# A change to a kernel

A Trainium2 kernel in raw Bass. Each change is traced through the code before it is run; then its result is given, and at the end why.

## The inputs

From the reference program:

~~~python
kernel_name = 'mk_flamingo_gated_d1_seqx_r4_f6b77b'
~~~

The reference program's inputs, by name, type and shape:

~~~text
x: float32 [8, 256, 512]
ctx_2048: float32 [8, 256, 512]
mask_SxS2_bc0: bool [256, 256]
mask_BxS2_bk0: bool [8, 256]
g_xattn: float32 [1]
g_ffn: float32 [1]
L0_xattn_Wq: float32 [512, 512]
L0_xattn_bq: float32 [512]
L0_xattn_Wk: float32 [128, 512]
L0_xattn_bk: float32 [128]
L0_xattn_Wv: float32 [128, 512]
L0_xattn_bv: float32 [128]
L0_xattn_Wo: float32 [512, 512]
L0_xattn_bo: float32 [512]
L0_ffn_gate: float32 [8, 512]
L0_ffn_expert_bias: float32 [8]
L0_ffn_w1: float32 [8, 256, 512]
L0_ffn_w2: float32 [8, 512, 256]
L0_ffn_w3: float32 [8, 256, 512]
L0_ffn_shared_w1: float32 [256, 512]
L0_ffn_shared_w2: float32 [512, 256]
L0_ffn_shared_w3: float32 [256, 512]
~~~

## The kernel

This version passes the check below. Parts that the changes do not touch are left out, as marked.

~~~python
from contextlib import ExitStack
import concourse.bass as bass
from concourse import mybir
ALU = mybir.AluOpType
ACT = mybir.ActivationFunctionType
AX_X = mybir.AxisListType.X
F32 = mybir.dt.float32
F32R = mybir.dt.float32r
BF16 = mybir.dt.bfloat16
U8 = mybir.dt.uint8
I32 = mybir.dt.int32
P = 128
B = 8
L = 256
D = 512
NT = L // P
DC = D // P
# ... lines 18 to 21 left out
CH = 4
E = 8
HID = 256
HC = HID // P
TILES = B * NT
UNITS = 32
LAG = 14
EPS = 1e-5
MASKED = -1e30
FLOOR = 1e25
ROW_PAD, ROW_MAX, STACK = 48, 65, 66
PREP = [(11, "T0"), (12, "T1"), (13, "K"), (14, "Q0"), (17, "Q1"), (20, "Q2"), (22, "Q3"), (25, "V0"), (26, "V1")]
# ... lines 34 to 41 left out
    at = (u, name)
    return b if at in MAXT else b - 1 if at in TAIL else b - 2 if at in TAIL2 else b + 1
def hold(eng, met, *waits):
    waits = [(s, n) for s, n in waits if not (isinstance(n, int) and n <= 0)]
    if all(isinstance(n, int) for _, n in waits):
        for s, n in waits:
            eng.wait_ge(s, n)
        return
    for _, n in waits:
        if not isinstance(n, int):
            eng.compute_val(n)
    eng.wait_ge(*met)
    for s, n in waits:
        eng.wait_ge(s, n)
def attention_phase(nc, y_d, xb_d, sc_d, gates, ident_b, w13, room, early, x, ctxT, bc_mask, bc_maskT, pad_mask, g_xattn, g_ffn, WqT, bq, WkT, bk, WvT, bv, WoT, bo,
          gateT, expert_bias, w13T, w2T, s1T, s2T, s3T, ident_in):
    probs, c_raw, q_sg = room
    w2, xb, y, sc_in, s_w2, s_tin, s_yw, s_xbw, s_scw = early
    with ExitStack() as ctx:
        def sb(name, shape, dt=F32):
            return ctx.enter_context(nc.sbuf_tensor(name, shape, dt))
        def sem(name):
            return ctx.enter_context(nc.semaphore(name))
# ... lines 65 to 67 left out
        k_d = dram("k_d", (B, G, HD + 1, 3, L))
        a_d = dram("a_d", (B, G, 32, CH * L))
        r_d = dram("r_d", (B, 2, G, 2 * L))
        def pair(name, cols):
            return sb(name + "_hi", [P, cols], F32R), sb(name + "_lo", [P, cols], F32R)
        Wq = pair("Wq", DC * D)
        Wk = sb("Wk", [P, DC * P])
        Wv = sb("Wv", [P, DC * P])
        Wo = pair("Wo", DC * D)
        S1 = pair("S1", DC * HID)
        S3 = pair("S3", DC * HID)
        S2 = pair("S2", HC * D)
        Gt = pair("Gt", DC * E)
        qst = sb("qst", [P, CH, 8, L], F32R)
        kst = sb("kst", [P, CH, 2, L], F32R)
        v_st = sb("v_st", [P, NT, G, 32])
        v_tmp = sb("v_tmp", [P, NT, P])
        a_sb = sb("a_sb", [P, 2, 2, L])
        a_dn = sb("a_dn", [P, DC, L])
        a_hi = sb("a_hi", [P, DC, L], F32R)
        a_lo = sb("a_lo", [P, DC, L], F32R)
        den = sb("den", [P, 64])
        rden = sb("rden", [P, 64])
        x_n = sb("x_n", [P, NT, D])
# ... lines 92 to 94 left out
        x2 = sb("x2", [P, NT, D])
        k_sg = q_sg[:, 1]
        s_g = sb("s_g", [P, HC, L])
        g_hi = sb("g_hi", [P, HC, L], F32R)
        g_lo = sb("g_lo", [P, HC, L], F32R)
        mneg = sb("mneg", [P, NT, L], BF16)
        mnegT = sb("mnegT", [P, NT, L], BF16)
        m_u8 = x2[:, 0, :].bitcast(U8)[:, 0:2 * NT * L].rearrange("p (w t k) -> p w t k", w=2, t=NT)
        row0 = x2[:, 0, :].bitcast(U8)[:, 2 * NT * L:2 * NT * L + L]
        unlike = x_bf[:, :, :, :].rearrange("p t c q -> p (t c q)")[:, 0:NT * L].rearrange("p (t k) -> p t k", t=NT)
        pad01 = x2[0:B, 1, 0:L]
        ones_b = sb("ones_b", [P, B], BF16)
        differs = sb("differs", [P, 1], BF16)
        general = sb("general", [B, 1], I32)
        same = sb("same", [B, 1])
        pad_u8 = x2[0:B, 1, L:2 * L].bitcast(U8)[:, 0:L]
        pad_f = g_hi[0:B, 0, :]
        ident = sb("ident", [P, P])
        bv_b = sb("bv_b", [P, P])
        tgbo = sb("tgbo", [P, D])
        bq_c = sb("bq_c", [P, CH])
        bk_c = sb("bk_c", [P, 1])
        eb_b = sb("eb_b", [P, E])
        mx = sb("mx", [P, 2, 65])
# ... lines 119 to 128 left out
        lg = sb("lg", [P, NT, E])
        eg = sb("eg", [P, NT, E])
        sg = sb("sg", [P, NT, E])
        sel = sb("sel", [P, NT, E])
        oh = sb("oh", [P, NT, E])
        cand = sb("cand", [P, NT, E])
        keep = sb("keep", [P, NT, E])
        sc = sb("sc", [P, NT, E])
        m1 = sb("m1", [P, NT])
        down = sb("down", [P, NT, E])
        ps1 = [ctx.enter_context(nc.psum_tensor(f"ps1_{i}", [P, 2, L], F32)) for i in range(2)]
# ... lines 140 to 145 stand in the diff
        s_whi = sem("s_whi")
        s_wlo = sem("s_wlo")
        s_prep = sem("s_prep")
        s_rows = sem("s_rows")
        s_cprep = sem("s_cprep")
        s_same = sem("s_same")
        s_count = sem("s_count")
        s_gate = sem("s_gate")
        s_padw = sem("s_padw")
# ... lines 155 to 157 left out
        s_ln1 = sem("s_ln1")
        s_rs1 = sem("s_rs1")
        s_xn1 = sem("s_xn1")
# ... lines 161 to 167 left out
        s_stk = [sem(f"s_stk{c}") for c in range(CH)]
# ... lines 169 to 193 left out
        s_rt = sem("s_rt")
        s_silu = sem("s_silu")
        s_act = sem("s_act")
        s_ghi = sem("s_ghi")
# ... lines 198 to 214 stand in the diff
            eng.wait_ge(s, n)
        N_PREP, N_0 = len(PREP), len(items(True, True, False, False))
        N_1, N_FULL = len(items(True, True, True, False)), len(items(True, True, True, True))
        N_7, N_8 = len(items(True, False, True, True)), len(items(False, False, True, True))
        assert N_FULL % 2 == 0
        BASE = N_PREP + N_0 + N_1
        def passes(eng, body, prepare):
            prepare(0, {name: k for k, (_, name) in enumerate(PREP)}, 0)
            body(0, True, True, False, False, N_PREP, N_PREP % 2)
            body(1, True, True, True, False, N_PREP + N_0, (N_PREP + N_0) % 2)
            with eng.Fori(2, B - 1) as i:
                body(i, True, True, True, True, i * N_FULL + (BASE - 2 * N_FULL), BASE % 2)
            n = BASE + N_FULL * (B - 3)
            body(B - 1, True, False, True, True, n, n % 2)
            n += N_7
            body(B, False, False, True, True, n, n % 2)
            n += N_8
            body(B + 1, False, False, False, True, n, n % 2)
        def numbered(attn, nxt, prev, old, base):
            order = items(attn, nxt, prev, old)
            idx = {name: base + k for k, (_, name) in enumerate(order)}
            par = {name: k for k, (_, name) in enumerate(order)}
            at = {u: [name for v, name in order if v == u] for u in range(UNITS)}
            return idx, par, at
        block = ctx.enter_context(nc.Block())
        @block.sync
        def _(sp):
            def f(ap):
                return ap.bitcast(F32)
            def load_weights(lot):
                for src, (_, dst) in zip(raws[lot], lots[lot]):
# ... lines 246 to 257 stand in the diff
                ready((s_thi, nb * NT), (s_xhi, nb * NT - 2 * NT))
                sp.dma_start(x_n[:, :, :], x[nb].rearrange("t p d -> p t d")).then_inc(s_x, 16)
            def load_context(nb):
                ready((s_vtmp, nb * NT))
                sp.dma_start(c_raw[:, :, :], ctxT[nb]).then_inc(s_c, 16)
            def store_k(nb, idx):
                ready((s_free, idx["K"] + 1))
# ... lines 265 to 267 left out
            def store_q(nb, c, idx):
                ready((s_free, idx[f"Q{c}"] + 1))
                sp.dma_start(q_d[nb, c, :, 0:2], f(q_sg[:, c % 2])).then_inc(s_qw[c % 2], 16)
                sp.dma_start(q_d[nb, c, :, 2], f(q_sg[:, c % 2, hi])).then_inc(s_qw[c % 2], 16)
            def load_stack(nb, c):
                ready((s_p2, nb * UNITS - UNITS + 8 * c + 8), (s_qw[c % 2], nb * 64 + 32 * (c // 2) + 32),
                      (s_kw, nb * 32 + 32))
                sp.dma_start(f(qst[0:ROW_PAD, c]), q_d[nb, c].rearrange("(s d) w q -> (d w) s q", d=HD))\
                  .then_inc(s_stk[c], 16)
                sp.dma_start(f(kst[0:ROW_PAD + 1, c]),
                             k_d[nb, 2 * c:2 * c + 2].rearrange("s d w q -> (d w) s q")[0:ROW_PAD + 1])\
                  .then_inc(s_stk[c], 16)
            def max_row(b, c, idx):
                ready((s_free, idx[f"MT{c}"] + 1))
                sp.dma_start(f(qst[ROW_MAX:ROW_MAX + 1, c]), f(mrow[:, c % 2, :])).then_inc(s_max, 16)
            def store_a(b, c):
                ready((s_aev, b * G + 2 * c + 2))
                sp.dma_start(a_d[b].rearrange("(w j) r (c q) -> (j r) w c q", w=2, c=CH)[:, :, c, :],
                             a_sb[:, c % 2]).then_inc(s_aw[c % 2], 16)
            def move_sums(b, c):
                ready((s_aev, b * G + 2 * c + 2), (s_rd, b * 2 + c // 2 - 1))
                for w in range(2):
                    row = 32 * c + 16 * w
                    sp.dma_start(den[row:row + 16, :], a_sb[HD:P:32, c % 2, w, :]).then_inc(s_den[c % 2], 16)
            def load_values(b, h):
                for i in range(2):
                    ready((s_aw[i], b * 32 + 16 * h + 16))
                ready((s_ln2, b * LN2))
                sp.dma_start(a_dn[:, 2 * h:2 * h + 2, :].rearrange("p c q -> p (c q)"),
                             a_d[b, :, 0:HD, 2 * L * h:2 * L * h + 2 * L]).then_inc(s_ar[h], 16)
            def store_r(b, h):
                ready((s_rd, b * 2 + h + 1))
                for i in range(2):
                    c = 2 * h + i
                    sp.dma_start(r_d[b, h, :, L * i:L * i + L], rden[32 * c:32 * c + 32, :]).then_inc(s_rw, 16)
            def load_r(b, h):
                ready((s_rw, b * 64 + 32 * h + 32), (s_ln2, b * LN2))
                sp.dma_start(f(a_lo[:, 2 * h:2 * h + 2, :].rearrange("p c q -> p (c q)")),
# ... lines 306 to 311 stand in the diff
                sp.dma_start(xb_d[bass.ds(b * NT, NT)].rearrange("t p n -> p t n"),
                             x_bf[:, :, :, :].rearrange("p t c q -> p t (c q)")).then_inc(s_xbw, 16)
            def store_scores(b):
                ready((s_rt, b * ROUTE + ROUTE))
                sp.dma_start(sc_d[bass.ds(b * NT, NT)].rearrange("t p e -> p t e"), sc[:, :, :]).then_inc(s_scw, 16)
            def store_y(b, t, idx):
                ready((s_free, idx[f"D{t}"] + 1))
                sp.dma_start(y_d[b * NT + t], x2[:, t, :]).then_inc(s_yw, 16)
            def first_tiles():
                for t in range(NT):
# ... lines 322 to 337 stand in the diff
                    if u == 0 and old and not prev:
                        first_tiles()
                    if u == 0 and nxt:
                        load_context(b + 1)
                    if u == 3 and nxt:
                        load_x(b + 1)
                    if u == 1 and prev:
                        max_row(b - 1, 3, idx)
                    if u == 3 and old:
# ... lines 347 to 352 stand in the diff
                        store_a(b - 1, c)
                    if u == 9 and attn:
                        max_row(b, 0, idx)
# ... lines 356 to 364 left out
                    if u == 14 and attn:
                        load_stack(b, 3)
# ... lines 367 to 374 left out
                    if nxt and u in (15, 18, 21, 23):
                        store_q(b + 1, {15: 0, 18: 1, 21: 2, 23: 3}[u], idx)
                    if nxt and u == 22:
                        load_stack(b + 1, 0)
# ... lines 379 to 383 left out
                    if u == 30 and nxt:
                        load_stack(b + 1, 1)
            passes(sp, body, prepare)
            for s, n in ((s_kw, 32 * B), (s_rw, 64 * B),
                         (s_qw[0], 64 * B), (s_qw[1], 64 * B), (s_aw[0], 32 * B), (s_aw[1], 32 * B)):
                sp.wait_ge(s, n)
# ... lines 390 to 396 stand in the diff
                pool.wait_ge(s_ln1, nb * LN + 4)
                if isinstance(nb, int) and nb == 0:
                    pool.wait_ge(s_prep, 1)
                pool.tensor_tensor(rs1[:, :], ve1[:, :], mhalf[:, :], ALU.pow).then_inc(s_rs1, 1)
# ... lines 401 to 403 left out
            def values(b, c, idx):
# ... lines 405 to 407 left out
                ready(*waits)
# ... lines 409 to 411 left out
            def normalise(b, h):
                pool.wait_ge(s_rr[h], b * 16 + 16)
                pool.wait_ge(s_ar[h], b * 16 + 16)
                half = a_dn[:, 2 * h:2 * h + 2, :]
                pool.tensor_tensor(half, half, a_lo[:, 2 * h:2 * h + 2, :].bitcast(F32), ALU.mult).then_inc(s_an, 1)
            def low_values(b, h):
                pool.wait_ge(s_ahi, b * 2 + h + 1)
                pool.tensor_tensor(a_lo[:, 2 * h:2 * h + 2, :], a_dn[:, 2 * h:2 * h + 2, :],
                                   a_hi[:, 2 * h:2 * h + 2, :].bitcast(F32), ALU.subtract).then_inc(s_alo, 1)
            def residual_bias(b):
                pool.wait_ge(s_xr, b * 16 + 16)
                if isinstance(b, int) and b == 0:
                    pool.wait_ge(s_cprep, 4)
                pool.tensor_tensor(x2[:, :, :], x2[:, :, :], tgbo[:, :].unsqueeze(1).broadcast_to([P, NT, D]), ALU.add)\
                    .then_inc(s_xrb, 1)
            def body(b, attn, nxt, prev, old, base, par0):
                idx, _, at = numbered(attn, nxt, prev, old, base)
# ... lines 429 to 443 left out
                    values(b + 1, 0, idx)
                if prev:
                    deviation2(b - 1, 0)
# ... lines 447 to 468 stand in the diff
            pool.wait_ge(s_w13, 16 * E)
            pool.wait_ge(s_pv, B * G)
            for e in range(E):
# ... lines 472 to 495 stand in the diff
                    t = int(name[1])
                    act.wait_ge(s_item, n + 1)
                    act.activation(x_hi[:, :, t * P:t * P + P], m[:, :].rearrange("p (c q) -> p c q", c=DC), ACT.Copy)\
                        .then_inc(s_thi, 1)
                elif name == "K":
                    act.wait_ge(s_item, n + 1)
                    wait(act, s_qw[1], b * 64)
                    act.activation(k_sg[:, hi, :], m[:, 0:L], ACT.Identity, bias=bk_c[:, 0:1]).then_inc(s_khi, 1)
                elif name[0] == "Q":
# ... lines 505 to 509 left out
                    act.activation(q_sg[:, c % 2, hi, :], m[:, 0:L], ACT.Identity, bias=bq_c[:, c:c + 1])\
# ... lines 511 to 518 left out
                elif name[0] == "H":
                    h = int(name[1])
                    act.wait_ge(s_item, n + 1)
                    act.activation(s_g[:, h, :], m[:, 0:L], ACT.Tanh, scale=0.5).then_inc(s_silu, 1)
            def exps(b, v):
                act.wait_ge(s_p2, b * UNITS + v + 1)
                wait(act, s_pv, b * G + (v - 8) // 4 + 1)
                act.activation(probs[:, v % 8, :], ps2[v % 2][:, :, :].rearrange("p h q -> p (h q)"), ACT.Exp,
                               scale=HD ** -0.5).then_inc(s_exp, 1)
            def values_out(b, g):
                act.wait_ge(s_pv, b * G + g + 1)
                wait(act, s_aw[(g // 2) % 2], b * 32 + 16 * (g // 4))
# ... lines 531 to 538 stand in the diff
                    for name in at[u]:
                        nb = batch_of(b, u, name)
                        item(name, nb, idx[name], (par0 + par[name]) % 2, idx)
                    if u in (16, 27) and prev:
                        h = u // 27
                        act.wait_ge(s_an, b * 2 - 2 + h + 1)
                        act.activation(a_hi[:, 2 * h:2 * h + 2, :], a_dn[:, 2 * h:2 * h + 2, :], ACT.Copy)\
                            .then_inc(s_ahi, 1)
                    if u == 7 and old:
                        act.wait_ge(s_free, idx["G"] + 1)
                        act.activation(eg[:, :, :], lg[:, :, :], ACT.Exp, scale=-1.0).then_inc(s_eg, 1)
                    if u in (5, 6) and old:
# ... lines 551 to 561 stand in the diff
                    w = v - 6
                    if w % 4 == 0 and (attn if w >= 0 else prev):
                        values_out(b if w >= 0 else b - 1, w % UNITS // 4)
            passes(act, body, prepare)
        @block.vector
        def _(dve):
            def stats1(nb, t):
                if t == 0:
# ... lines 570 to 576 stand in the diff
                    dve.wait_ge(s_ln1, nb * LN + 3)
                    dve.tensor_scalar(ve1[:, :], mv1[:, :, 1], EPS, None, ALU.add).then_inc(s_ln1, 1)
            def norm1(nb, t):
                dve.wait_ge(s_rs1, nb + 1)
                dve.tensor_scalar(x_n[:, t, :], x_n[:, t, :], mv1[:, t, 0:1], rs1[:, t:t + 1],
# ... lines 582 to 606 stand in the diff
                hold(dve, (s_const, 16 * N_CONST), (s_ln2, b * LN2 + 3 * t + 1))
                dve.bn_aggr(mv2[:, t, :], st2[:, t, :]).then_inc(s_ln2, 1)
                dve.wait_ge(s_ln2, b * LN2 + 3 * t + 2)
                dve.tensor_scalar(ve2[:, t:t + 1], mv2[:, t, 1:2], EPS, None, ALU.add).then_inc(s_ln2, 1)
            def norm2(b, t):
                dve.wait_ge(s_rs2, b * NT + t + 1)
                dve.tensor_scalar(x_n[:, t, :], x2[:, t, :], mv2[:, t, 0:1], rs2[:, t:t + 1],
                                  ALU.subtract, ALU.mult).then_inc(s_xn2, 1)
            def route(b, which):
                def best(dst):
                    return [lambda: dve.tensor_reduce(m1[:, :], sel[:, :, :], AX_X, ALU.max),
                            lambda: dve.tensor_tensor(oh[:, :, :], sel[:, :, :], spread(m1), ALU.is_ge),
                            lambda: dve.tensor_tensor(cand[:, :, :], oh[:, :, :], down[:, :, :], ALU.mult),
                            lambda: dve.tensor_reduce(m1[:, :], cand[:, :, :], AX_X, ALU.max),
                            lambda: dve.tensor_tensor(dst[:, :, :], down[:, :, :], spread(m1), ALU.is_equal)]
                def spread(v):
                    return v[:, :].unsqueeze(2).broadcast_to([P, NT, E])
                steps = [lambda: dve.tensor_scalar(eg[:, :, :], eg[:, :, :], 1.0, None, ALU.add),
                         lambda: dve.reciprocal(sg[:, :, :], eg[:, :, :]),
                         lambda: dve.tensor_tensor(sel[:, :, :], sg[:, :, :],
                                                   eb_b[:, :].unsqueeze(1).broadcast_to([P, NT, E]), ALU.add)]
                steps += best(keep)
                steps += [lambda: dve.scalar_tensor_tensor(sel[:, :, :], keep[:, :, :], MASKED, sel[:, :, :],
                                                           ALU.mult, ALU.add)]
                steps += best(oh)
                steps += [lambda: dve.tensor_tensor(keep[:, :, :], keep[:, :, :], oh[:, :, :], ALU.add),
                          lambda: dve.tensor_tensor(sc[:, :, :], keep[:, :, :], sg[:, :, :], ALU.mult)]
# ... lines 634 to 641 left out
            def item(name, b, n, par):
                m = psm[par]
# ... lines 644 to 648 left out
                elif name == "K":
                    dve.wait_ge(s_khi, b + 1)
                    dve.scalar_tensor_tensor(k_sg[:, lo, :], m[:, 0:L], bk_c[:, 0:1], k_sg[:, hi, :].bitcast(F32),
                                             ALU.add, ALU.subtract).then_inc(s_free, 1)
                elif name[0] == "Q":
                    dve.wait_ge(s_qhi, b * CH + k + 1)
                    dve.scalar_tensor_tensor(q_sg[:, k % 2, lo, :], m[:, 0:L], bq_c[:, k:k + 1],
                                             q_sg[:, k % 2, hi, :].bitcast(F32),
                                             ALU.add, ALU.subtract).then_inc(s_free, 1)
                elif name[0] == "V":
                    dve.wait_ge(s_item, n + 1)
                    wait(dve, s_vst, b * CH)
                    dve.tensor_tensor(v_tmp[:, k, :], m[:, 0:P], bv_b[:, :], ALU.add).then_inc(s_free, 1)
                    dve.sem_inc(s_vtmp, 1)
                elif name[:2] == "MT":
                    dve.wait_ge(s_item, n + 1)
                    wait(dve, s_max, b * 64 + 16 * (k - 1))
                    dve.tensor_scalar(mrow[:, k % 2, :], m[0:16, 0:P], -1.0, FLOOR, ALU.mult, ALU.min)\
                        .then_inc(s_free, 1)
                elif name[0] == "W":
                    dve.wait_ge(s_item, n + 1)
                    dve.wait_ge(s_xrb, b + 1)
                    dve.scalar_tensor_tensor(x2[:, k, :], m[:, :], gates[:, 0:1], x2[:, k, :],
                                             ALU.mult, ALU.add).then_inc(s_free, 1)
# ... lines 673 to 676 left out
                elif name[0] == "G":
                    dve.wait_ge(s_item, n + 1)
                    dve.tensor_copy(lg[:, :, :].rearrange("p t e -> p (t e)"), m[:, 0:NT * E]).then_inc(s_free, 1)
                elif name[0] == "H":
                    dve.wait_ge(s_silu, b * HC + k + 1)
                    dve.scalar_tensor_tensor(s_g[:, k, :], s_g[:, k, :], 1.0, m[:, 0:L], ALU.add, ALU.mult)\
                        .then_inc(s_act, 1)
                    dve.wait_ge(s_act, b * HC + k + 1)
                    dve.scalar_tensor_tensor(s_g[:, k, :], m[:, L:2 * L], 0.5, s_g[:, k, :], ALU.mult, ALU.mult)\
                        .then_inc(s_free, 1)
                elif name[0] == "D":
                    dve.wait_ge(s_item, n + 1)
                    dve.scalar_tensor_tensor(x2[:, k, :], m[:, :], gates[:, 1:2], x2[:, k, :],
                                             ALU.mult, ALU.add).then_inc(s_free, 1)
            def split_weight(lot, k):
                dve.wait_ge(s_whi, (N_W[lot - 1] if lot else 0) + k + 1)
# ... lines 693 to 702 stand in the diff
                    if attn:
                        g, w = u // 4, u % 4
                        c = g // 2
                        dve.wait_ge(s_p1, b * UNITS + u + 1)
# ... lines 707 to 714 stand in the diff
                        norm1(b + 1, u - 9)
                    if u in (4, 19) and prev:
                        h = u // 19
                        for i in range(2):
                            dve.wait_ge(s_den[i], b * 64 - 64 + 32 * h + 32)
                        wait(dve, s_rw, b * 64 - 128 + 32 * h + 32)
                        dve.reciprocal(rden[64 * h:64 * h + 64, :], den[64 * h:64 * h + 64, :]).then_inc(s_rd, 1)
                    if u in (6, 7) and old:
                        h = u - 6
                        dve.wait_ge(s_ghi, b * HC - 2 * HC + h + 1)
                        dve.tensor_tensor(g_lo[:, h, :], s_g[:, h, :], g_hi[:, h, :].bitcast(F32), ALU.subtract)\
                            .then_inc(s_glo, 1)
                    for name in at[u]:
                        nb = batch_of(b, u, name)
                        item(name, nb, idx[name], (par0 + par[name]) % 2)
# ... lines 730 to 738 left out
            passes(dve, body, prepare)
        @block.tensor
        def _(pe):
# ... lines 742 to 755 left out
            def item(name, b, n, par, idx):
                m = psm[par]
                wait(pe, s_free, n - 1)
                k = int(name[-1]) if name[-1].isdigit() else 0
                if name[0] in "TX":
                    if name[0] == "T":
                        pe.wait_ge(s_xn1, b * NT + k + 1)
                    else:
                        pe.wait_ge(s_xn2, b * NT + k + 1)
                    for c in range(DC):
                        last = pe.transpose(m[:, c * P:c * P + P], x_n[:, k, c * P:c * P + P], ident[:, :])
                elif name == "K":
                    pe.wait_ge(s_c, b * 16 + 16)
                    last = plain_mm(m[:, 0:L], [Wk[:, c * P:c * P + P] for c in range(DC)], [c_raw[:, c, :] for c in range(DC)])
# ... lines 770 to 772 left out
                elif name[0] == "Q":
                    pe.wait_ge(s_free, idx["T1"] + 1)
                    last = split_mm(m[:, 0:L], cols(Wq, D, k * P, k * P + P), toks(x_hi, x_lo, 0, L))
                elif name[:2] == "MT":
                    pe.wait_ge(s_mx, b * UNITS + 8 * k + 8)
                    last = pe.transpose(m[0:65, 0:P], mx[:, k % 2, :], ident[:, :])
# ... lines 779 to 785 stand in the diff
                    for t in range(NT):
                        last = split_mm(m[:, t * E:t * E + E], toks(x_hi, x_lo, t * P, t * P + P), cols(Gt, E, 0, E))
                elif name[0] == "H":
                    pe.wait_ge(s_free, idx["X1"] + 1)
                    for i, w in enumerate((S1, S3)):
                        last = split_mm(m[:, i * L:i * L + L], cols(w, HID, k * P, k * P + P), toks(x_hi, x_lo, 0, L))
                elif name[0] == "D":
                    pe.wait_ge(s_glo, b * HC + HC)
                    last = split_mm(m[:, :], toks(g_hi, g_lo, k * P, k * P + P, HC), cols(S2, D, 0, D, HC))
                last.then_inc(s_item, 1)
            def pass1(b, u, masked):
# ... lines 797 to 800 left out
                wait(pe, s_mx, b * UNITS + u - 1)
                o = ps1[u % 2]
                for i in range(2):
                    h = R * (g % 2) + 2 * hp + i
                    last = pe.matmul(o[:, i, :], qst[0:ROW_MAX, c, h, t * P:t * P + P], kst[0:ROW_MAX, c, g % 2, :],
                              start=(i == 0 or not masked), stop=not masked)
                if masked:
                    last = pe.matmul(o[:, :, :], ident_b[:, :], mneg[:, t:t + 1, :].broadcast_to([P, 2, L]),
                                     start=False, stop=True)
                last.then_inc(s_p1, 1)
            def pass2(b, v, masked):
                g, w = v // 4, v % 4
                c, hp, kc = g // 2, w // 2, w % 2
                if v % 8 == 0:
                    pe.wait_ge(s_max, (b * CH + c + 1) * 16)
                wait(pe, s_exp, b * UNITS + v - 1)
                h = R * (g % 2) + 2 * hp
                o = ps2[v % 2]
                if masked:
                    pe.matmul(o[:, :, :], ident_b[:, :], mnegT[:, kc:kc + 1, :].broadcast_to([P, 2, L]),
                              start=True, stop=False)
                pe.matmul(o[:, :, :], kst[0:STACK, c, g % 2, kc * P:kc * P + P], qst[0:STACK, c, h:h + 2, :],
                          start=not masked, stop=True).then_inc(s_p2, 1)
            def pv(b, g):
                pe.wait_ge(s_exp, b * UNITS + 4 * g + 4)
                if g % 2 == 0:
                    pe.wait_ge(s_vst, b * CH + g // 2 + 1)
                wait(pe, s_aev, b * G + g - 1)
                o = psa[g % 2]
                for kc in range(NT):
                    for j in range(R):
                        slot = (4 * g + 2 * (j // 2) + kc) % 8
                        last = pe.matmul(o[32 * j:32 * j + 32, 0:L], v_st[:, kc, g, :],
# ... lines 834 to 843 stand in the diff
            def program(masked):
# ... lines 845 to 850 stand in the diff
                            for name in at[u]:
                                if (name[:2] == "MT") == last:
                                    item(name, batch_of(b, u, name), idx[name], (par0 + par[name]) % 2, idx)
                        side(False)
                        v = u - LAG
                        if attn if v >= 0 else prev:
                            pass2(b if v >= 0 else b - 1, v % UNITS, masked)
                        w = v - 5
# ... lines 859 to 870 stand in the diff
LN = 4
LN2 = 6
ROUTE = 16
def expert_phase(nc, y_d, xb_d, sc_d, gates, ident_b, w13, early, out):
    LAG_T, LAG_D = 2, 3
    w2, xb, y, sc, s_w2, s_tin, s_yw, s_xbw, s_scw = early
    with ExitStack() as ctx:
        def sb(name, shape, dt=F32):
            return ctx.enter_context(nc.sbuf_tensor(name, shape, dt))
        def sem(name):
            return ctx.enter_context(nc.semaphore(name))
        up = sb("up", [P, 2, HID])
        hid = sb("hid", [P, 2, HID], BF16)
        hidT = sb("hidT", [P, 2, HC, P], BF16)
        res = sb("res", [P, 2, D])
        ps_h = [ctx.enter_context(nc.psum_tensor(f"ps_h{i}", [P, 2, HID], F32)) for i in range(4)]
        ps_t = [ctx.enter_context(nc.psum_tensor(f"ps_t{i}", [P, HC, P], BF16)) for i in range(2)]
        ps_o = [ctx.enter_context(nc.psum_tensor(f"ps_o{i}", [P, D], F32)) for i in range(2)]
# ... lines 889 to 896 left out
        def wait(eng, s, n):
            if isinstance(n, int) and n <= 0:
                return
            eng.wait_ge(s, n)
        K = 2 * E
        block = ctx.enter_context(nc.Block())
        def passes(eng, body):
            body(0, True, False)
            with eng.Fori(1, TILES // 2) as i:
                body(i, True, True)
            body(TILES // 2, False, True)
        @block.sync
        def _(sp):
            def load(i, t):
                wait(sp, s_up, i * K + t * E - E)
# ... lines 912 to 918 left out
            sp.wait_ge(s_yw, 32 * B)
            sp.wait_ge(s_xbw, 16 * B)
            sp.wait_ge(s_scw, 16 * B)
# ... lines 922 to 931 left out
        def _(pool):
            pool.wait_ge(s_w2, 16 * E)
        @block.tensor
        def _(pe):
            def products(i, k):
                t, e = k // E, k % E
                if e == 0:
                    pe.wait_ge(s_tin[t], i * 48 + 48)
                wait(pe, s_hid, i * K + k - 3)
# ... lines 941 to 944 left out
            def turn(i, k):
                pe.wait_ge(s_hid, i * K + k + 1)
                wait(pe, s_hTc, i * K + k - 1)
# ... lines 948 to 950 left out
            def down(i, k):
                t, e = k // E, k % E
                pe.wait_ge(s_hTc, i * K + k + 1)
                if isinstance(i, int) and i == 0 and k == 0:
                    pe.wait_ge(s_w2, 16 * E)
# ... lines 956 to 961 left out
            def body(i, this, last):
# ... lines 963 to 970 left out
        def _(act):
            def body(i, this, last):
                if not this:
                    return
                for k in range(K):
                    t, e = k // E, k % E
                    act.wait_ge(s_up, i * K + k + 1)
                    wait(act, s_hid, i * K + k - 1)
# ... lines 979 to 981 left out
        def _(dve):
            def gated(i, k):
                t, e = k // E, k % E
                dve.wait_ge(s_sl, i * K + k + 1)
                wait(dve, s_hT, i * K + k - 1)
                dve.scalar_tensor_tensor(hid[:, k % 2, :], ps_h[k % 4][:, 1, :], sc[:, t, e:e + 1], up[:, k % 2, :],
                                         ALU.mult, ALU.mult).then_inc(s_hid, 1)
            def turned(i, k):
                dve.wait_ge(s_hT, i * K + k + 1)
                wait(dve, s_dn, i * K + k - 1)
                dve.tensor_copy(hidT[:, k % 2], ps_t[k % 2][:, :, :]).then_inc(s_hTc, 1)
            def result(i, k):
                t = k // E
                dve.wait_ge(s_dn, i * K + k + 1)
                wait(dve, s_out[t], i * 16)
                dve.scalar_tensor_tensor(res[:, t, :], ps_o[t][:, :], gates[:, 1:2], y[:, t, :], ALU.mult, ALU.add)                   .then_inc(s_res, 1)
            def body(i, this, last):
# ... lines 999 to 1007 left out
def build(nc, x, ctxT, bc_mask, bc_maskT, pad_mask, g_xattn, g_ffn, WqT, bq, WkT, bk, WvT, bv, WoT, bo,
# ... lines 1009 to 1012 left out
    with ExitStack() as ctx:
        gates = ctx.enter_context(nc.sbuf_tensor("gates", [P, 2], F32))
        ident_b = ctx.enter_context(nc.sbuf_tensor("ident_b", [P, P], BF16))
        w13 = ctx.enter_context(nc.sbuf_tensor("w13", [P, E, DC, 2 * HID], BF16))
        probs = ctx.enter_context(nc.sbuf_tensor("probs", [P, 8, 2 * L], F32))
        c_raw = ctx.enter_context(nc.sbuf_tensor("c_raw", [P, DC, L], F32))
        q_sg = ctx.enter_context(nc.sbuf_tensor("q_sg", [P, 2, 2, L], F32R))
# ... lines 1020 to 1023 left out
        def sem(name):
            return ctx.enter_context(nc.semaphore(name))
# ... lines 1026 to 1032 left out
def kernel(**inputs):
# ... lines 1034 to 1043 left out
    w13 = np.concatenate([w1, w3], axis=1)
# ... lines 1045 to 1070 left out
~~~

## The check

Each version is built for the chip and then run in the instruction-level simulator with its race detector on. The run must end, and the outputs must be finite and agree with the reference within bounds. A version can fail by a data race, a semaphore race, a deadlock, NaN or inf, wrong values, a read of memory that it has not written, or a refusal by the build. The simulator fills memory that was never written with NaN and refuses most reads of bytes that still belong to an earlier tile. The race detector takes semaphore waits and drains, with what follows from them, as order. Queue order serves between TensorE's matmuls and transposes, except in the row-tile case below; on another engine it does not order a compute instruction's write after an earlier compute instruction's read, whatever the distance. It also counts as data races, when nothing orders them, two engines on one PSUM bank and 32-partition quadrant, reads included; two matmuls from different row tiles of one tiling mode into one bank and quadrant; and two Pool instructions in which different Q7 cores both read or both write the same 16 partitions, the cores being counted from each operand's start partition. A wait on an engine's compute instruction covers its earlier compute instructions. Most reads of SBUF or PSUM bytes last written under another tensor's name are refused, padding included.

## Change 1, to the kernel above

~~~diff
--- before.py
+++ after.py
@@ -140,6 +140,8 @@
         ps2 = [ctx.enter_context(nc.psum_tensor(f"ps2_{i}", [P, 2, L], F32)) for i in range(2)]
         psa = [ctx.enter_context(nc.psum_tensor(f"psa_{i}", [P, 512], F32)) for i in range(2)]
         psm = [ctx.enter_context(nc.psum_tensor(f"psm_{i}", [P, 512], F32)) for i in range(2)]
+        s_ident = sem("s_ident")
+        s_mask = sem("s_mask")
         s_const = sem("s_const")
         s_wraw = [sem(f"s_wraw{i}") for i in range(3)]
         s_wkv = sem("s_wkv")
@@ -198,17 +200,16 @@
         s_glo = sem("s_glo")
         s_w13 = sem("s_w13")
         hi, lo = 0, 1
-        N_CONST = 12
-        pr = probs[:, :, :].rearrange("p s n -> p (s n)")
-        def raw(n, slot):
-            return pr[:, slot * 512:slot * 512 + n]
+        N_MASK, N_CONST = 4, 7
+        pr = w13[:, :, :, :].bitcast(F32).rearrange("p e c n -> p (e c n)")
+        def raw(n, col):
+            return pr[:, col:col + n]
         lots = [[(Wq, raw(DC * D, 0))],
-                [(S2, raw(HC * D, 6)), (Gt, den[:, 0:DC * E]), (S1, a_sb[:, :, :, :].rearrange("p a b q -> p (a b q)")),
-                 (S3, a_dn[:, :, :].rearrange("p c q -> p (c q)"))],
-                [(Wo, raw(DC * D, 0))]]
-        raws = [[WqT], [s2T, gateT, s1T, s3T], [WoT]]
-        N_W = [1, 5, 6]
-        SPLIT_AT = {1: (1, 0), 2: (1, 1), 3: (1, 2), 5: (1, 3), 12: (2, 0)}
+                [(Wo, raw(DC * D, 2048))],
+                [(S2, raw(HC * D, 4096)), (Gt, raw(DC * E, 7168)), (S1, raw(DC * HID, 5120)), (S3, raw(DC * HID, 6144))]]
+        raws = [[WqT], [WoT], [s2T, gateT, s1T, s3T]]
+        N_W = [1, 2, 6]
+        SPLIT_AT = {(0, 26): (1, 0), (1, 2): (2, 0), (1, 3): (2, 1), (1, 4): (2, 2), (1, 6): (2, 3)}
         def wait(eng, s, n):
             if isinstance(n, int) and n <= 0:
                 return
@@ -246,12 +247,16 @@
                     sp.dma_start(dst, src).then_inc(s_wraw[lot], 16)
             sp.dma_start(x_n[:, :, :], x[0].rearrange("t p d -> p t d")).then_inc(s_x, 16)
             load_weights(0)
+            sp.dma_start(Wk[:, :], WkT).then_inc(s_wkv, 16)
             sp.dma_start(c_raw[:, :, :], ctxT[0]).then_inc(s_c, 16)
-            sp.dma_start(Wk[:, :], WkT).then_inc(s_wkv, 16)
             sp.dma_start(Wv[:, :], WvT).then_inc(s_wkv, 16)
-            sp.wait_ge(s_cprep, 3)
+            consts = [(bv_b[:, :], bv.partition_broadcast(P)),
+                      (gates[:, 0:1], g_xattn.partition_broadcast(P)), (gates[:, 1:2], g_ffn.partition_broadcast(P)),
+                      (tgbo[:, :], bo.partition_broadcast(P)), (eb_b[:, :], expert_bias.partition_broadcast(P))]
+            for dst, src in consts:
+                sp.dma_start(dst, src).then_inc(s_const, 16)
+            sp.wait_ge(s_cprep, 1)
             sp.dma_start(k_d[:, :, HD, 0], f(pad_f[:, :]).unsqueeze(1).broadcast_to([B, G, L])).then_inc(s_padw, 16)
-            load_weights(1)
             def ready(*waits):
                 hold(sp, (s_const, 16 * N_CONST), *waits)
             def load_x(nb):
@@ -306,6 +311,8 @@
                              r_d[b, h].unsqueeze(1).broadcast_to([G, HD, 2 * L])).then_inc(s_rr[h], 16)
             def load_residual(b):
                 ready((s_yw, b * 32))
+                if isinstance(b, int) and b == 0:
+                    sp.wait_ge(s_cprep, 5)
                 sp.dma_start(x2[:, :, :], x[b].rearrange("t p d -> p t d")).then_inc(s_xr, 16)
             def store_xb(b, idx):
                 ready((s_xbf, b * NT + NT))
@@ -322,16 +329,17 @@
                     for dst, src in ((xb[:, t], xb_d[t]), (y[:, t], y_d[t]), (sc_in[:, t], sc_d[t])):
                         sp.dma_start(dst, src).then_inc(s_tin[t], 16)
             def prepare(nb, idx, par):
-                ready((s_wlo, N_W[0]))
-                load_weights(2)
                 store_k(nb, idx)
-                for c in range(CH):
-                    store_q(nb, c, idx)
-                for c in range(2):
-                    if c == 0:
-                        ready((s_prep, 2))
-                        ready((s_padw, 16))
-                    load_stack(nb, c)
+                store_q(nb, 0, idx)
+                store_q(nb, 1, idx)
+                ready((s_padw, 16))
+                ready((s_rows, 4))
+                load_stack(nb, 0)
+                store_q(nb, 2, idx)
+                ready((s_rows, 8))
+                load_stack(nb, 1)
+                store_q(nb, 3, idx)
+                ready((s_rows, 16))
             def body(b, attn, nxt, prev, old, base, par0):
                 idx, _, at = numbered(attn, nxt, prev, old, base)
                 for u in range(UNITS):
@@ -347,6 +355,8 @@
                         store_xb(b - 2, idx)
                     if u == 6 and attn:
                         load_stack(b, 2)
+                    if isinstance(b, int) and b == 0 and u in (7, 16):
+                        load_weights({7: 1, 16: 2}[u])
                     if prev and u in (1, 8, 17):
                         c = {1: 1, 8: 2, 17: 3}[u]
                         move_sums(b - 1, c)
@@ -390,7 +400,13 @@
         @block.gpsimd
         def _(pool):
             pool.memset(mhalf[:, :], -0.5).then_inc(s_prep, 1)
-            pool.memset(mx[:, :, :], 0.0)
+            pool.memset(mx[:, :, :], 0.0).then_inc(s_prep, 1)
+            def rows(c):
+                tiles = ((qst[64:STACK, c], 0.0), (kst[64:STACK, c], 1.0), (qst[0:64, c], 1.0), (kst[0:64, c], 0.0))
+                for k, (tile, value) in enumerate(tiles):
+                    if c or k:
+                        pool.wait_ge(s_rows, 4 * c + k)
+                    pool.memset(tile.bitcast(F32), value).then_inc(s_rows, 1)
             def ready(*waits):
                 hold(pool, (s_prep, 4 + E), *waits)
             def deviation1(nb):
@@ -447,22 +463,29 @@
                     deviation2(b - 1, 1)
                 if nxt:
                     values(b + 1, 1, None)
+                if isinstance(b, int) and b == 1:
+                    pool.wait_ge(s_wlo, N_W[2])
+                    for e in range(E // 2):
+                        pool.dma_start(w13[:, e], w13T[e]).then_inc(s_w13, 16)
+                if isinstance(b, int) and b == B - 1:
+                    for e in range(E // 2, E):
+                        pool.dma_start(w13[:, e], w13T[e]).then_inc(s_w13, 16)
             def prepare(nb, idx, par):
+                pool.wait_ge(s_prep, 2)
+                rows(0)
+                pool.wait_ge(s_rows, 4)
                 deviation1(nb)
-                pool.wait_ge(s_rs1, 1)
-                pool.memset(qst[64:STACK].bitcast(F32), 0.0)
-                pool.memset(kst[64:STACK].bitcast(F32), 1.0).then_inc(s_rows, 1)
-                pool.wait_ge(s_rows, 1)
-                pool.memset(qst[0:64].bitcast(F32), 1.0)
-                pool.memset(kst[0:64].bitcast(F32), 0.0).then_inc(s_prep, 1)
-                pool.wait_ge(s_prep, 2)
+                pool.wait_ge(s_xn1, NT)
+                rows(1)
+                pool.wait_ge(s_rows, 8)
                 pool.memset(v_st[:, :, :, :], 0.0).then_inc(s_prep, 1)
                 pool.wait_ge(s_prep, 3)
                 pool.memset(v_st[:, :, :, HD:HD + 1], 1.0).then_inc(s_prep, 1)
+                rows(2)
+                rows(3)
+                pool.wait_ge(s_rows, 16)
                 for e in range(E):
                     pool.memset(down[:, :, e:e + 1], float(E - e)).then_inc(s_prep, 1)
-                for e in range(E):
-                    pool.dma_start(w13[:, e], w13T[e]).then_inc(s_w13, 16)
                 values(nb, 0, idx)
                 values(nb, 1, None)
             passes(pool, body, prepare)
@@ -472,24 +495,18 @@
                 pool.dma_start(w2[:, e], w2T[e]).then_inc(s_w2, 16)
         @block.scalar
         def _(act):
-            consts = [(ident[:, :], ident_in),
-                      (bq_c[:, :], bq), (bk_c[:, :], bk),
-                      (bv_b[:, :], bv.partition_broadcast(P)), (tgbo[:, :], bo.partition_broadcast(P)),
-                      (eb_b[:, :], expert_bias.partition_broadcast(P)),
-                      (gates[:, 0:1], g_xattn.partition_broadcast(P)), (gates[:, 1:2], g_ffn.partition_broadcast(P)),
-                      (m_u8[:, 0], bc_mask.rearrange("(t p) k -> p t k", p=P)),
-                      (m_u8[:, 1], bc_maskT.rearrange("(t p) k -> p t k", p=P)),
-                      (row0, bc_mask[0].partition_broadcast(P)), (pad_u8[:, :], pad_mask)]
-            for dst, src in consts:
+            act.dma_start(ident[:, :], ident_in).then_inc(s_ident, 16)
+            masks = [(m_u8[:, 0], bc_mask.rearrange("(t p) k -> p t k", p=P)),
+                     (row0, bc_mask[0].partition_broadcast(P)), (pad_u8[:, :], pad_mask),
+                     (m_u8[:, 1], bc_maskT.rearrange("(t p) k -> p t k", p=P))]
+            for dst, src in masks:
+                act.dma_start(dst, src).then_inc(s_mask, 16)
+            for dst, src in ((bk_c[:, :], bk), (bq_c[:, :], bq)):
                 act.dma_start(dst, src).then_inc(s_const, 16)
-            act.wait_ge(s_const, 16 * N_CONST)
-            act.activation(gates[:, :], gates[:, :], ACT.Tanh).then_inc(s_gate, 1)
             def high_weight(lot, k):
                 act.wait_ge(s_wraw[lot], 16 * len(lots[lot]))
                 w, src = lots[lot][k]
                 act.activation(w[hi][:, :], src, ACT.Copy).then_inc(s_whi, 1)
-            for k in range(N_W[0]):
-                high_weight(0, k)
             def item(name, b, n, par, idx):
                 m = psm[par]
                 if name in ("T0", "T1"):
@@ -531,8 +548,12 @@
                 wait(act, s_den[(g // 2) % 2], b * 64 + 32 * (g // 4))
                 act.activation(a_sb[:, (g // 2) % 2, g % 2, :], psa[g % 2][:, 0:L], ACT.Copy).then_inc(s_aev, 1)
             def prepare(nb, idx, par):
+                high_weight(0, 0)
                 for _, name in PREP:
+                    if name == "K":
+                        act.wait_ge(s_const, 16 * N_CONST)
                     item(name, nb, idx[name], idx[name] % 2, idx)
+                act.activation(gates[:, :], gates[:, :], ACT.Tanh).then_inc(s_gate, 1)
             def body(b, attn, nxt, prev, old, base, par0):
                 idx, par, at = numbered(attn, nxt, prev, old, base)
                 for u in range(UNITS):
@@ -551,11 +572,8 @@
                         h = u - 5
                         act.wait_ge(s_free, idx[f"H{h}"] + 1)
                         act.activation(g_hi[:, h, :], s_g[:, h, :], ACT.Copy).then_inc(s_ghi, 1)
-                    if isinstance(b, int) and b == 0:
-                        if u in SPLIT_AT:
-                            high_weight(*SPLIT_AT[u])
-                        if u == LAG:
-                            act.wait_ge(s_wlo, N_W[2])
+                    if isinstance(b, int) and (b, u) in SPLIT_AT:
+                        high_weight(*SPLIT_AT[b, u])
                     v = u - LAG
                     if attn if v >= 0 else prev:
                         exps(b if v >= 0 else b - 1, v % UNITS)
@@ -570,7 +588,10 @@
                     dve.wait_ge(s_x, nb * 16 + 16)
                 dve.bn_stats(st1[:, t, :], x_n[:, t, :]).then_inc(s_ln1, 1)
                 if t == NT - 1:
-                    hold(dve, (s_const, 16 * N_CONST), (s_ln1, nb * LN + 2))
+                    if isinstance(nb, int):
+                        dve.wait_ge(s_ln1, nb * LN + 2)
+                    else:
+                        hold(dve, (s_const, 16 * N_CONST), (s_ln1, nb * LN + 2))
                     for i in range(NT):
                         last = dve.bn_aggr(mv1[:, i, :], st1[:, i, :])
                     last.then_inc(s_ln1, 1)
@@ -582,25 +603,27 @@
                                   ALU.subtract, ALU.mult).then_inc(s_xn1, 1)
             for t in range(NT):
                 stats1(0, t)
-            dve.wait_ge(s_const, 16 * N_CONST)
             dve.memset(ones_b[:, :], 1.0).then_inc(s_same, 1)
+            dve.wait_ge(s_mask, 16 * N_MASK)
             dve.tensor_tensor(unlike, m_u8[:, 0], row0.unsqueeze(1).broadcast_to([P, NT, L]), ALU.not_equal).then_inc(s_same, 1)
+            for t in range(NT):
+                norm1(0, t)
             dve.wait_ge(s_same, 2)
             dve.tensor_reduce(differs[:, :], unlike, mybir.AxisListType.XY, ALU.max).then_inc(s_same, 1)
-            dve.tensor_scalar(mneg[:, :, :], m_u8[:, 0], MASKED, None, ALU.mult).then_inc(s_cprep, 1)
-            dve.tensor_scalar(mnegT[:, :, :], m_u8[:, 1], MASKED, None, ALU.mult).then_inc(s_cprep, 1)
-            for t in range(NT):
-                norm1(0, t)
-            dve.wait_ge(s_count, 1)
-            dve.tensor_copy(general[:, :], psa[0][0:B, 0:1]).then_inc(s_same, 1)
-            dve.tensor_scalar(same[:, :], psa[0][0:B, 0:1], 0.0, None, ALU.is_equal).then_inc(s_same, 1)
-            dve.wait_ge(s_same, 5)
-            dve.scalar_tensor_tensor(pad01, row0[0:B], same[:, 0:1], pad_u8[:, :], ALU.mult, ALU.max).then_inc(s_same, 1)
-            dve.wait_ge(s_same, 6)
-            dve.tensor_scalar(pad_f[:, :], pad01, MASKED, None, ALU.mult).then_inc(s_cprep, 1)
-            dve.wait_ge(s_gate, 1)
-            dve.tensor_scalar(tgbo[:, :], tgbo[:, :], gates[:, 0:1], None, ALU.mult).then_inc(s_cprep, 1)
-            dve.tensor_copy(ident_b[:, :], ident[:, :]).then_inc(s_cprep, 1)
+            def padding():
+                dve.wait_ge(s_count, 1)
+                dve.tensor_copy(general[:, :], psa[0][0:B, 0:1]).then_inc(s_same, 1)
+                dve.tensor_scalar(same[:, :], psa[0][0:B, 0:1], 0.0, None, ALU.is_equal).then_inc(s_same, 1)
+                dve.wait_ge(s_same, 5)
+                dve.scalar_tensor_tensor(pad01, row0[0:B], same[:, 0:1], pad_u8[:, :], ALU.mult, ALU.max).then_inc(s_same, 1)
+                dve.wait_ge(s_same, 6)
+                dve.tensor_scalar(pad_f[:, :], pad01, MASKED, None, ALU.mult).then_inc(s_cprep, 1)
+            def constants():
+                dve.tensor_scalar(mneg[:, :, :], m_u8[:, 0], MASKED, None, ALU.mult).then_inc(s_cprep, 1)
+                dve.tensor_scalar(mnegT[:, :, :], m_u8[:, 1], MASKED, None, ALU.mult).then_inc(s_cprep, 1)
+                dve.wait_ge(s_gate, 1)
+                dve.tensor_scalar(tgbo[:, :], tgbo[:, :], gates[:, 0:1], None, ALU.mult).then_inc(s_cprep, 1)
+                dve.tensor_copy(ident_b[:, :], ident[:, :]).then_inc(s_cprep, 1)
             def norm2_stats(b, t, n):
                 dve.wait_ge(s_free, n + 1)
                 dve.bn_stats(st2[:, t, :], x2[:, t, :]).then_inc(s_ln2, 1)
@@ -693,10 +716,14 @@
                 w, src = lots[lot][k]
                 dve.tensor_tensor(w[lo][:, :], src, w[hi][:, :].bitcast(F32), ALU.subtract).then_inc(s_wlo, 1)
             def prepare(nb, idx, par):
-                for k in range(N_W[0]):
-                    split_weight(0, k)
                 for _, name in PREP:
+                    if name == "Q0":
+                        padding()
+                    if name == "K":
+                        split_weight(0, 0)
+                        dve.wait_ge(s_const, 16 * N_CONST)
                     item(name, nb, idx[name], idx[name] % 2)
+                constants()
             def body(b, attn, nxt, prev, old, base, par0):
                 idx, par, at = numbered(attn, nxt, prev, old, base)
                 for u in range(UNITS):
@@ -707,8 +734,8 @@
                         h = R * (g % 2) + 2 * (w % 2)
                         dve.tensor_reduce(mx[:, c % 2, 0:8 * NT].rearrange("p (h t) -> p h t", t=NT)[:, h:h + 2, w // 2], ps1[u % 2][:, :, :], AX_X, ALU.max)\
                             .then_inc(s_mx, 1)
-                    if isinstance(b, int) and b == 0 and u in SPLIT_AT:
-                        split_weight(*SPLIT_AT[u])
+                    if isinstance(b, int) and (b, u) in SPLIT_AT:
+                        split_weight(*SPLIT_AT[b, u])
                     if u in (7, 8) and nxt:
                         stats1(b + 1, u - 7)
                     if u in (9, 10) and nxt:
@@ -779,7 +806,7 @@
                 elif name[0] == "W":
                     pe.wait_ge(s_alo, b * 2 + 2)
                     if isinstance(b, int) and b == 0:
-                        pe.wait_ge(s_wlo, N_W[2])
+                        pe.wait_ge(s_wlo, N_W[1])
                     last = split_mm(m[:, :], toks(a_hi, a_lo, k * P, k * P + P), cols(Wo, D, 0, D))
                 elif name[0] == "G":
                     pe.wait_ge(s_free, idx["X1"] + 1)
@@ -834,10 +861,12 @@
                                          probs[:, slot, (j % 2) * L:(j % 2) * L + L], start=(kc == 0), stop=(kc == 1))
                 last.then_inc(s_pv, 1)
             def prepare(nb, idx, par):
+                pe.wait_ge(s_ident, 16)
                 for _, name in PREP:
                     if name == "K":
+                        pe.wait_ge(s_same, 3)
+                        pe.matmul(psa[0][0:B, 0:1], ones_b[:, :], differs[:, :], start=True, stop=True).then_inc(s_count, 1)
                         pe.wait_ge(s_wkv, 32)
-                        pe.wait_ge(s_cprep, 5)
                     if name == "Q0":
                         pe.wait_ge(s_wlo, N_W[0])
                     item(name, nb, idx[name], idx[name] % 2, idx)
@@ -845,6 +874,8 @@
                 def body(b, attn, nxt, prev, old, base, par0):
                     idx, par, at = numbered(attn, nxt, prev, old, base)
                     for u in range(UNITS):
+                        if isinstance(b, int) and b == 1 and u == UNITS - 1:
+                            pe.wait_ge(s_wlo, N_W[2])
                         if attn:
                             pass1(b, u, masked)
                         def side(last):
@@ -859,12 +890,12 @@
                         if w % 4 == 0 and (attn if w >= 0 else prev):
                             pv(b if w >= 0 else b - 1, w % UNITS // 4)
                         side(True)
-                passes(pe, body, prepare)
-            pe.wait_ge(s_same, 3)
-            pe.matmul(psa[0][0:B, 0:1], ones_b[:, :], differs[:, :], start=True, stop=True).then_inc(s_count, 1)
+                passes(pe, body, lambda nb, idx, par: None)
+            prepare(0, {name: k for k, (_, name) in enumerate(PREP)}, 0)
             pe.wait_ge(s_same, 5)
             rows = pe.value_load(general[0:1, 0:1], min_val=0, max_val=P)
             with pe.If(rows > 0):
+                pe.wait_ge(s_cprep, 5)
                 program(True)
             with pe.Else():
                 program(False)
~~~

### Trace

1. Hunks in order.
- New semaphores `s_ident`, `s_mask`.
- `N_MASK, N_CONST = 4, 7`; raw weights are staged in `w13` viewed as F32; lots reordered, `N_W = [1, 2, 6]`, `SPLIT_AT` keyed by (b, u).
- SP: five constant loads move here; the `k_d` pad store waits `s_cprep` 1.
- `load_residual(0)` waits `s_cprep` 5.
- SP `prepare`: stores and stack loads interleaved, gated on `s_rows` 4, 8, 16.
- SP body 0: lots 1 and 2 load at u = 7 and 16.
- Pool: the `mx` memset increments `s_prep`; new `rows(c)`.
- Pool body: `w13` loads at b = 1 (e 0..3) and b = 7 (e 4..7).
- Pool `prepare` reordered.
- ACT: loads split over `s_ident`, `s_mask`, `s_const`; tanh moves to the end of `prepare`; the `s_wlo` wait at `LAG` goes.
- DVE: `stats1` drops the `s_const` wait for integer nb; `padding()` and `constants()` move into `prepare`.
- PE: W waits `N_W[1]`; count matmul inside `prepare`; `prepare` runs before the `If`; new wait at b = 1, u = 31.

2. Counts. `s_const`: five SP loads plus `bk`, `bq` make 7, so 112. `s_mask`: 4 loads, 64. `s_prep`: `mhalf` 1, `mx` 2, `v_st` 3 and 4, `down` 8 more, total 12 = `4 + E`. `s_cprep`: `pad_f` 1, `mneg` 2, `mnegT` 3, `tgbo` 4, `ident_b` 5; Pool's wait for 4 still names `tgbo`. `s_same`: `ones_b` 1, `unlike` 2, `differs` 3, `general` 4, `same` 5, `pad01` 6. All agree.

3. Staging in `w13`. One partition holds 8·4·512 bf16 = 8192 F32 columns, 1024 per expert. Wq takes 0..2047 (e0, e1), Wo 2048..4095 (e2, e3), S2 4096..5119, S1 5120..6143, S3 6144..7167, Gt 7168..7199. These are disjoint and in bounds. The DMAs write and the engines read under the name `w13`. Do the final loads overwrite staging still being read? `pool.wait_ge(s_wlo, N_W[2])` at b = 1 needs all six DVE splits, each behind its ACT copy through `s_whi`. The b = 7 loads come later on Pool, after that wait. It closes both groups.

4. Weights in time? Wo is split at (0, 26) and W(0) waits `s_wlo` 2. Lot 2 splits at body 1, u = 2, 3, 4, 6 with `s_whi` waits 3..6, matching `N_W[1] + k + 1`. The `old` flag is first true in body 2, and PE's wait for 6 sits at body 1, u = 31. The `items` table that places G, H and D is left out.

5. Cycle in the prologue? PE: T0 and T1 need `s_xn1`, from `norm1(0, t)`, after `s_rs1` from Pool's `deviation1`, which follows `rows(0)` and needs only `s_ln1` 4. At K, PE waits `s_same` 3, issued before DVE's `prepare`. DVE's `padding()` before Q0 waits `s_count`, which PE raises before K. ACT's tanh follows its Q3 item, and DVE's `constants()` follows its own V1 item. ACT's Q2 reuses `q_sg` slot 0 behind `store_q(0, 0)`, issued early on SP. SP's `s_padw` needs `s_cprep` 1, raised before DVE's Q0. Pool's `s_rows` needs only `s_xn1` 2. No loop closes.

6. `rows(c)` on Pool. Each memset waits `s_rows` ≥ 4c + k, so the chain is serial; the first follows `s_prep` 2. `rows(2)` starts after the `v_st` column memset with no wait on it: partitions 64..65 are served by core 0 counted from the operand's start, while core 4 serves them in `v_st[:, ..., HD:HD + 1]`. Is that the Q7 write-write case? The memset of `qst[64:STACK, 2]` waits `s_rows` 8, which was reached before both `v_st` memsets, so `pool.memset(v_st[:, :, :, HD:HD + 1], 1.0).then_inc(s_prep, 1)` is unordered against it.

7. Following it. The check counts "two Pool instructions in which different Q7 cores both read or both write the same 16 partitions, the cores being counted from each operand's start partition". The `v_st` column memset starts at partition 0: partitions 64..79 belong to core 4. `qst[64:STACK, 2]` starts at 64: partitions 64, 65 belong to core 0. Both write that 16-partition group. Between them stands only `pool.wait_ge(s_rows, 8)`, a count from the last memset of `rows(1)`, which precedes `v_st`. The Trainium skill, GPSIMD Engine Reference, states that a core starts the next Pool instruction once its own share is done, so program order does not separate them.

8. Does the rule need shared bytes? The rule names partitions only. The code fences disjoint tensors exactly this way: the old `prepare` put `pool.wait_ge(s_rs1, 1)` before the `qst[64:STACK]` memset, which overlaps nothing in bytes. The new code puts `s_prep` 2 before `rows(0)`, `s_xn1` ≥ NT before `rows(1)` (covering the `pow` through `norm1`), `s_rows` 8 before `v_st`, and `s_rows` 16 before `down`. Every change of start partition is fenced but the step from `v_st` into `rows(2)`, where the last wait is `s_rows` 8 and `s_prep` 4 is not awaited.

9. Other moved accesses.
- `ident_b` copy by DVE reads `ident`: DVE items follow PE's T0, which follows `s_ident` 16.
- Tanh on `gates` follows ACT's `s_const` wait at K.
- `psa[0]`: the count matmul, then DVE reads in `padding()`; PE passes `s_same` 5 before any `pv`.
- `x2` aliases `m_u8`, `row0`, `pad01`: `load_residual(0)` waits `s_cprep` 5, past all DVE readers.
- `unlike` aliases `x_bf`; `differs` is done long before later writers, whose lines are left out.
- `pad_f` in `g_hi` is read by the `k_d` DMA; SP waits `s_padw`, and ACT's writes follow exps that depend on the stack loads.
- `mneg` in the masked branch is gated by `s_cprep` 5.
- `load_stack(0, 0)` follows `s_rows` 4, stack 1 follows 8, stacks 2 and 3 follow 16.
- `mx`: `rows(0)` follows `s_prep` 2, and DVE's writes follow pass 1, which follows `s_rows`.

10. Semaphore soundness. `s_wkv` is awaited at 32, `s_mask` at 64, `s_const` at 112, `s_wraw[2]` at 64: full counts. `s_rows` and `s_cprep` each come from one engine in order. `s_qw[0]` ≥ 32 in `load_stack(0, 0)` is awaited before `store_q(0, 2)` issues; `s_qw[1]` ≥ 32 likewise before `store_q(0, 3)`.

11. Weighing. Counts, staging and the prologue's cycles hold. The one open point is the pair of Pool memsets, `v_st` column and `qst[64:STACK, 2]`, writing partitions 64..65 from different cores with no wait between them. It occurs on every schedule, in Pool's `prepare`, ahead of anything in the bodies. The forecast is a data race reported there.

Verdict before the run: it fails with a data race (chance of passing: 14 in 100).

### Result

The version failed with a data race.

~~~text
RaceCondition: Serialization hazard (Pool instruction with Q7 core 4 writing SBUF partitions 64-79 then Pool instruction with Q7 core 0 writing SBUF partitions 64-79): the earlier instruction is Pool instruction #18 and engine Pool is only synchronized with Pool instructions through #17 when the current instruction issues; two Q7 cores both reading, or both writing, the same 16 SBUF partitions at the same time can corrupt data and hang the Pool engine (seen on trn2 hardware). Make the Pool engine wait for the earlier instruction's completion before it issues the current one.
Earlier instruction:
I-771 :  PL Memset wait:S[s_prep]>=3 out=[dt.float32@v_st_set+16:[[512, 128], [32, 16]]] mode=Const constant=1065353216  update:S[s_prep]++1
Current instruction:
I-773 :  PL Memset wait:S[s_rows]>=8 out=[dt.float32@qst_set+528384:[[8192, 2], [1, 2048]]] mode=Const constant=0  update:S[s_rows]++1
~~~

## Trying a fix

Steps 6 to 8 found this fault. Earlier instruction #18 is the `v_st` column memset, core 4, raising `s_prep` to 4; the current one is `rows(2)`'s first `qst` memset, core 0, waiting only `s_rows` 8. Pool needs a wait for `s_prep` 4 between them.

~~~diff
--- before.py
+++ after.py
@@ -482,4 +482,5 @@
                 pool.wait_ge(s_prep, 3)
                 pool.memset(v_st[:, :, :, HD:HD + 1], 1.0).then_inc(s_prep, 1)
+                pool.wait_ge(s_prep, 4)
                 rows(2)
                 rows(3)
~~~

The counts 1, 2, 3, 4 come from `mhalf`, `mx` and the two `v_st` memsets, so `s_prep` 4 is the column memset's completion. The `down` increments follow this wait on Pool, so they cannot fill it early, and it waits only on work already issued. The remaining Pool changes of start partition are fenced. The main risk is a second fault that this early stop hid, in the staging through `w13` or in left-out lines. Chance of passing: 78 in 100.

The patched version passed the check.

The run confirms that waiting for `s_prep` 4 cures the fault; the patched version was not run on a chip. It adds only the order that this pair needs and gives up the overlap of the column memset with the first memset of `rows(2)`. The forecast's "remaining Pool changes of start partition are fenced" holds for the printed memsets, but rests on left-out lines for `values`. The printed lines show no other place to mend.

## Why change 1 failed

The deciding rule comes from the check and the message: two different Q7 cores writing one 16-partition group need a completion wait, even on different tensors. Before the change the column memset had no such wait either, but the `down[:, :, e:e + 1]` memsets that followed also start at partition 0 and keep each core on its own partitions. The message reports corruption and hangs on trn2; this pair was not run on a chip.

The trace in hindsight. The forecast was right. Steps 6 and 7 decided it, and the message settles the question of step 8: shared bytes are not needed.

Step 8 goes beyond the printed code in "Every change of start partition is fenced but the step from `v_st` into `rows(2)`": `values(nb, 0, idx)` is partly left out, so the claim was checked only for the printed memsets. The patched version met no other such hazard.

Step 1 is false in "`stats1` drops the `s_const` wait for integer nb": when all counts are integers, `hold` returns before `eng.wait_ge(*met)`, so the old code made no such wait there and the new branch changes nothing. The verdict did not rest on it.

Step 4 rested on the left-out `items` table, step 9 on the left-out writers of `x_bf`. The trace named no second fault, and the patched version showed none in the simulator.

To carry over. When Pool instructions are reordered, look for pairs, neighbouring or not, that both write or both read one group of 16 partitions, and whose start partitions give that group to different cores. For each such pair, check that Pool waits for the earlier instruction's completion before the later one issues. A wait on the earlier instruction's own increment gives this, and so does a wait that reaches a later Pool compute instruction, directly or through another engine, as `s_xn1` reaches the `pow`. A wait inside a helper such as `rows(c)` may already be met before an instruction placed between two calls.
